# A change to a kernel

A Trainium2 kernel in raw Bass. Each change is traced through the code before it is run; then its result is given, and at the end why.

## The inputs

The reference program's inputs, by name, type and shape:

~~~text
L0_attn_a_x: float32 [4, 1024, 128]
L0_attn_a_Wqkv: float32 [384, 128]
L0_attn_a_bqkv: float32 [384]
L0_attn_a_Wo: float32 [128, 128]
L0_attn_a_bo: float32 [128]
L0_attn_b_W_in: float32 [2, 512, 128]
L0_attn_b_conv_w: float32 [2, 256, 4]
L0_attn_b_conv_b: float32 [2, 256]
L0_attn_b_W_x: float32 [2, 40, 256]
L0_attn_b_W_dt: float32 [2, 256, 8]
L0_attn_b_b_dt: float32 [2, 256]
L0_attn_b_A_log: float32 [2, 256, 16]
L0_attn_b_D: float32 [2, 256]
L0_attn_b_W_out: float32 [2, 128, 256]
L0_ffn_gate_weight: float32 [8, 128]
L0_ffn_shared_gate_up: float32 [1876, 128]
L0_ffn_shared_down: float32 [128, 938]
L0_ffn_experts_gate_up: float32 [8, 1876, 128]
L0_ffn_experts_down: float32 [8, 128, 938]
~~~

## The kernel

This version passes the check below. Parts that the changes do not touch are left out, as marked.

~~~python
from contextlib import ExitStack
import concourse.bass as bass
from concourse import mybir
import numpy as np
F32 = mybir.dt.float32
BF16 = mybir.dt.bfloat16
I32 = mybir.dt.int32
U32 = mybir.dt.uint32
ALU = mybir.AluOpType
ACT = mybir.ActivationFunctionType
AX = mybir.AxisListType
ds = bass.ds
P = 128
B, T, D = 4, 1024, 128
NT = B * T // P
TPB = T // P
EPS = 1e-5
H, HD = 16, 8
HG = 32 // HD
NG = H // HG
NW = P // 32
# ... lines 22 to 36 stand in the diff
QUARTERS = 4
IN_FLIGHT = 8
LATE = 2
COMBINED = 6
COMBINE_AFTER = 4
ROW = D + 1
NL, DI, NS, TAPS, RANK = 2, 256, 16, 4, 8
HALF = DI // P
STREAMS = 2
XR = 2 * NS + RANK
SEG = 512
def wait(eng, sem, value):
    if isinstance(value, int) and value <= 0:
        return
    eng.wait_ge(sem, value)
def hybrid_block_kernel(nc, a, out):
    ctx = ExitStack()
    with ctx:
        def sb(name, shape, dt=F32, scope=ctx):
            return scope.enter_context(nc.sbuf_tensor(name, shape, dt))
        def sem(name, scope=ctx):
# ... lines 58 to 64 stand in the diff
        row_stats = sb("row_stats", [P, NT, 6])
        apart = sb("apart", [P, NT])
        ones_tile = sb("ones_tile", [P, NT])
        all_ones = sb("all_ones", [P, P])
        before = sb("before", [P, P])
        ahead = sb("ahead", [P, E])
        tile_number = sb("tile_number", [P, SLOTS])
        tile_start = sb("tile_start", [P, SLOTS])
        token_row = sb("token_row", [P, 2 * NT], I32)
        nobody = sb("nobody", [P, ROW], I32)
        routed = [nc.dram_tensor(f"routed_{n}", (SLOTS * P, ROW), F32, kind="Internal").ap() for n in range(2)]
        expert_out = [nc.dram_tensor(f"expert_out_{n}", (2 * B * T + P, D), F32, kind="Internal").ap() for n in range(2)]
        x_in = sem("x_in")
        small_in = sem("small_in")
        experts_in = sem("experts_in")
        prefilled = sem("prefilled")
        def load_x(sp):
            x_d = a["x"].rearrange("(t p) d -> p t d", p=P)
            x_s = X[:].rearrange("p (t d) -> p t d", d=D)
# ... lines 84 to 94 stand in the diff
                sp.dma_start(dst[:], a[name]).then_inc(experts_in, 16)
            for n in range(E, -1, -1):
                load_expert(sp, n, experts_in)
        lodgers_in = sem("lodgers_in")
        row_summed = sem("row_summed")
        s_out = sem("s_out")
        summed = [0]
# ... lines 102 to 108 stand in the diff
            sp.wait_ge(s_nobody, 16)
            for dst in routed:
                sp.dma_start(dst.rearrange("(t p) r -> p t r", p=P), nobody[:].bitcast(F32).unsqueeze(1).to_broadcast([P, SLOTS, ROW])).then_inc(prefilled, 16)
        def row_sums(dve, t):
            dve.bn_stats(row_stats[:, ds(t, 1), :], X[:, ds(t * D, D)]).then_inc(row_summed, 1)
        def whole(x):
            return x
        def variances(dve, s_stats, s_var, of=whole, nth=1):
# ... lines 117 to 125 left out
            dve.scalar_tensor_tensor(gap, gap, 0.25, gap, ALU.mult, ALU.mult).then_inc(s_stats, 1)
            dve.wait_ge(s_stats, nth * 2)
            dve.tensor_tensor(var, var, gap, ALU.add).then_inc(s_var, 1)
        def inverses(dve, s_std, s_rstd, nth=1, of=whole):
            dve.wait_ge(s_std, nth)
            dve.reciprocal(of(rstd[:]), of(rstd[:])).then_inc(s_rstd, 1)
            dve.wait_ge(s_rstd, nth)
        def deviations(act, s_var, s_std, nth=1, of=whole):
            act.wait_ge(s_var, nth)
            act.activation(of(rstd[:]), of(rstd[:]), ACT.Sqrt).then_inc(s_std, 1)
        def layernorm(dve, dst, t):
            return dve.tensor_scalar(dst, X[:, ds(t * D, D)], mean[:, ds(t, 1)], rstd[:, ds(t, 1)], ALU.subtract, ALU.mult)
        def attention():
            scope = ExitStack()
            with scope:
                def tb(name, shape, dt=F32):
                    return sb(name, shape, dt, scope)
                def ts(name):
                    spent.append(sem("at_" + name, scope))
                    return spent[-1]
# ... lines 146 to 165 left out
                own = tb("own", [P, 2, 2, P])
                ysum = tb("ysum", [P, P])
                yT = tb("yT", [P, P])
                score_ps = scope.enter_context(nc.psum_tensor("score_ps", [P, NG, SEG], F32))
                turn_ps = scope.enter_context(nc.psum_tensor("turn_ps", [P, NG, P], F32))
                pv_ps = scope.enter_context(nc.psum_tensor("pv_ps", [P, 2, SEG], F32))
                qkv_ps = scope.enter_context(nc.psum_tensor("qkv_ps", [P, SEG], F32))
# ... lines 173 to 204 left out
                with nc.Block() as block:
                    @block.sync
                    def _(sp):
# ... lines 208 to 213 left out
                    def _(pool):
                        pool.wait_ge(small_in, SMALL)
                        def body(n, r):
# ... lines 217 to 236 left out
                    def _(act):
# ... lines 238 to 242 left out
                        def body(n, r):
# ... lines 244 to 288 left out
                    def _(dve):
# ... lines 290 to 298 left out
                        def body(n, r):
# ... lines 300 to 357 left out
                    def _(pe):
                        pe.wait_ge(small_in, SMALL)
                        spread_count, mask_count, turned_count = (pe.alloc_register(x) for x in ("spread_count", "mask_count", "turned_count"))
                        def products(r, half):
                            for g in range(half * NG // 2, (half + 1) * NG // 2):
                                for w in range(NW):
                                    for odd in range(2):
                                        mm = pe.matmul(pv_ps[32 * g:32 * g + 32, odd, 0:2 * P].rearrange("p (j c) -> p j c", j=2)[:, :, 32 * w:32 * w + 32],
# ... lines 366 to 369 left out
                        def v_of(r, windows, at):
                            for w in windows:
                                for odd in range(2):
                                    mm = pe.matmul(qkv_ps[64 * odd:64 * odd + 64, (at + w % 2) * P:(at + w % 2 + 1) * P], xnT[:, r % B, 32 * w:32 * w + KW],
                                                   wqkvT[:, 2 * D:3 * D], start=True, stop=True)
                            return mm
                        def body(n, r):
                            if alive(n, r + 1):
# ... lines 378 to 385 left out
                                for w in range(NW):
                                    for g in range(NG):
                                        mm = pe.matmul(score_ps[32 * w:32 * w + 32, g, 0:HG * KW], qT[32 * g:32 * g + 32, s, 32 * w:32 * w + 32],
# ... lines 389 to 396 left out
                            if alive(n, r - 1):
# ... lines 398 to 401 left out
                                for g in range(NG):
                                    mm = pe.transpose(turn_ps[:, g, :], probs[:, s, 2 * g:2 * g + 2, :].rearrange("p h k -> p (h k)"), ident[:])
                                mm.then_inc(s_turn, 1)
                            if alive(n, r + 2):
# ... lines 406 to 410 left out
                                mm = v_of(r + 2, (0, 1), 2)
                                mm.then_inc(s_qkv, 1)
                            if alive(n, r - 1):
# ... lines 414 to 417 left out
                                for g in range(NG):
                                    mm = pe.transpose(turn_ps[:, g, :], probs[:, s, H // 2 + 2 * g:H // 2 + 2 * g + 2, :].rearrange("p h k -> p (h k)"), ident[:])
                                mm.then_inc(s_turn, 1)
# ... lines 421 to 424 left out
                            if alive(n, r - 1):
# ... lines 426 to 429 left out
                                pe.wait_ge(s_turned, 2 * t + 2 if isinstance(t, int) else turned_count)
# ... lines 431 to 439 left out
                        run(pe.Fori, body)
        def ffn(n):
            scope = ExitStack()
            with scope:
                def tb(name, shape, dt=F32):
                    return sb(f"f{n}_" + name, shape, dt, scope)
                def ts(name):
# ... lines 447 to 455 stand in the diff
                        return sb(f"f{n}_" + name, shape, dt, inner)
                    scratch = tb("scratch", [P, LATE * SEG])
                    probs, rest, chosen, taken = (scratch[:, k * NT * E:(k + 1) * NT * E].rearrange("p (t e) -> p t e", e=E) for k in range(4))
                    top = tb("top", [P, NT])
                    next_top = tb("next_top", [P, NT])
                    red = tb("red", [P, NT])
                    many = tb("many", [P, max(E * NT, SLOTS * E)])
# ... lines 463 to 474 left out
                    place_i = tb("place_i", [P, 2, NT], I32)
                    expert_f = tb("expert_f", [P, SLOTS])
                    weights_at = tb("weights_at", [P, SLOTS // UNROLL + 1, UNROLL], I32)
                    xin = tb("xin", [P, 2, ROW])
# ... lines 479 to 511 stand in the diff
                                chunk(g, c, follows)
                                if isinstance(g, int):
                                    after(g, c)
                        group(groups[0], False)
# ... lines 516 to 520 left out
                    EARLY_GROUPS, LATE_GROUPS = range(GROUPS - LATE), range(GROUPS - LATE, GROUPS)
                    def run(fori, body, before=lambda m: None):
                        def turn(m):
                            before(m)
                            for i in range(UNROLL):
                                body(m * UNROLL + i, i % 2, i)
# ... lines 527 to 530 left out
                    def exists(t):
                        return not isinstance(t, int) or 0 <= t < SLOTS
                    with nc.Block() as block:
                        @block.vector
                        def _(dve):
                            count = [0]
                            def own(ins):
                                count[0] += 1
                                ins.then_inc(s_r, 1)
                                dve.wait_ge(s_r, count[0])
                            def per_token(x):
                                return x.unsqueeze(2).to_broadcast([P, NT, E])
                            variances(dve, s_stats, s_var)
# ... lines 544 to 550 stand in the diff
                            logits = xt_ps[:, 0:NT * E].rearrange("p (t e) -> p t e", e=E)
                            def shift():
                                dve.wait_ge(s_logit, 1)
                                own(dve.tensor_reduce(red[:], logits, AX.X, ALU.max))
                                dve.tensor_tensor(probs, logits, per_token(red[:]), ALU.subtract).then_inc(s_shift, 1)
                            def choose(it, best, choice):
                                own(dve.tensor_reduce(best[:], it[:], AX.X, ALU.max))
                                own(dve.tensor_tensor(chosen, it[:], per_token(best[:]), ALU.is_equal))
# ... lines 559 to 578 left out
                            def count_tiles():
                                dve.wait_ge(s_count, 1)
                                own(dve.tensor_copy(sums[:], count_ps[:, 1]))
                                for e in range(E):
                                    ins = dve.tensor_tensor_scan(upto[:, :, e], ones_tile[:], sums[:, :, e], 0.0, ALU.mult, ALU.add)
# ... lines 584 to 600 left out
                            def find_experts():
# ... lines 602 to 607 left out
                                full = SLOTS // UNROLL
                                by_turn = expert_f[:, 0:full * UNROLL].rearrange("p (m i) -> p m i", i=UNROLL)
                                dve.tensor_copy(weights_at[:, 0:full, :], by_turn)
                                dve.tensor_copy(weights_at[:, full, 0:SLOTS % UNROLL], expert_f[:, full * UNROLL:SLOTS]).then_inc(s_route, 1)
                            router = [normalise, choose_first, choose_second, shares, lambda: None, count_tiles, find_places, find_experts]
                            def chunk(g, c, follows):
# ... lines 614 to 618 left out
                                dve.tensor_tensor(acts[c % 2][w], gates[w, c % 2, :], up_half, ALU.mult).then_inc(s_hS, 1)
                                if follows and c == 2:
                                    end(g - 1)
                            def end(g):
                                dve.wait_ge(s_tS, g + 1)
                                dve.tensor_tensor(X[:, ds(g * SEG, SEG)], X[:, ds(g * SEG, SEG)], ta_ps[:], ALU.add).then_inc(s_xS, 1)
                            def beside(g, c):
                                if g == 0:
                                    if c + 2 < GROUPS:
                                        normalise_rows(c + 2)
                                    elif c == NC - 1:
                                        shift()
# ... lines 631 to 647 stand in the diff
                                    dve.wait_ge(s_back, k + 1)
                                    dve.tensor_copy(back_to[:, 1 - s:2 - s], back[:, 1 - s:2 - s])
                                    dve.wait_ge(s_down, t)
                                    dve.tensor_copy(yout[:, 1 - s, :], y_ps[:, 0:D]).then_inc(s_y, 1)
                            run(dve.Fori, body)
                            SHARES = [(j, g, w) for c in range(QUARTERS) for g, w in ((G0, w0), (G1, w1)) for j in range(c * NT // QUARTERS, (c + 1) * NT // QUARTERS)]
                            def combine(first, stop):
                                final = []
                                for j, g, w in SHARES[first:stop]:
# ... lines 657 to 659 left out
                                    ins = dve.scalar_tensor_tensor(X[:, j * D:(j + 1) * D], g[:, j, :], w[:, j:j + 1], X[:, j * D:(j + 1) * D],
                                                                   ALU.mult, ALU.add)
                                ins.then_inc(s_sum, 1)
# ... lines 663 to 675 left out
                        def _(act):
                            deviations(act, s_var, s_std)
                            def copy_columns(g):
                                act.wait_ge(s_turn, g + 1)
                                act.activation(cols[:, g * SEG:(g + 1) * SEG], (ta_ps, tb_ps)[g % 2][:], ACT.Copy).then_inc(s_cols, 1)
# ... lines 681 to 687 left out
                            def chunk(g, c, follows):
# ... lines 689 to 691 left out
                                act.activation(gates[chunk_rows(c), c % 2, :], up_ps[0:P if c < NC - 1 else ITAIL, 2 * (c % 2), :], ACT.Silu).then_inc(s_gS, 1)
                                if follows and c == 0:
                                    copy_out(g - 1)
                            def copy_out(g):
                                act.wait_ge(s_dS, g * NC + NC)
                                wait(act, s_tS, g)
                                act.activation(out_cols[:], y_ps[:], ACT.Copy).then_inc(s_yS, 1)
                            shared(act.Fori, chunk, copy_out, EARLY_GROUPS, beside)
                            act.wait_ge(s_route, 1)
                            act.activation(late_cols[:], cols[:, LATE_GROUPS[0] * SEG:GROUPS * SEG], ACT.Copy).then_inc(s_late, 1)
                            def next_columns(t, s):
                                act.wait_ge(s_tx, t + 1)
                                act.activation(xT[:, s, :], xt_ps[:, 0:P], ACT.Copy).then_inc(s_xT2, 1)
                            def body(t, s, i):
# ... lines 706 to 724 stand in the diff
                        @block.tensor
                        def _(pe):
                            pe.wait_ge(experts_in, EXPERTS_IN)
                            def turn(g):
# ... lines 729 to 735 stand in the diff
                                for t in range(g * GROUP, (g + 1) * GROUP):
                                    mm = pe.matmul(xt_ps[:, t * E:(t + 1) * E], cols[:, t * P:(t + 1) * P], gateT[:], start=True, stop=True)
                                if g == GROUPS - 1:
                                    mm.then_inc(s_logit, 1)
                            def beside(g, c):
                                if g == 0:
                                    if c + 1 < GROUPS:
                                        turn(c + 1)
# ... lines 744 to 748 left out
                            def chunk(g, c, follows):
                                k = g * NC + c
                                tokens = late_cols[:, (g - LATE_GROUPS[0]) * SEG:(g - LATE_GROUPS[0] + 1) * SEG] if isinstance(g, int) and g in LATE_GROUPS else cols[:, ds(g * SEG, SEG)]
                                wait(pe, s_hS, k - 1)
                                if c < NC - 1:
# ... lines 754 to 760 stand in the diff
                                elif follows:
                                    down(g - 1, NC - 1)
                                if follows and c == 1:
                                    turn_out(g - 1)
                            def down(g, c):
# ... lines 766 to 768 left out
                                pe.wait_ge(s_hS, g * NC + (c + 1))
                                pe.matmul(y_ps[:], experts[w, DOWN_AT + c * D:DOWN_AT + (c + 1) * D], acts[c % 2][w], start=(c == 0), stop=(c == NC - 1), skip_group_check=True).then_inc(s_dS, 1)
                            def turn_out(g):
                                pe.wait_ge(s_yS, g + 1)
                                wait(pe, s_xS, g)
                                for i in range(GROUP):
                                    mm = pe.transpose(ta_ps[:, i * P:(i + 1) * P], out_cols[:, i * P:(i + 1) * P], ident[:])
                                mm.then_inc(s_tS, 1)
                            def end(g):
                                down(g, NC - 1)
                                turn_out(g)
                            turn(0)
                            pe.wait_ge(s_cols, 1)
# ... lines 782 to 791 stand in the diff
                                if not isinstance(m, int) or m > 0:
                                    where[-1] = nc.tensor.snap(tile_before, min_val=0, max_val=(E - 1) * EXPERT)
                                found_tiles = UNROLL if not isinstance(m, int) or m < SLOTS // UNROLL else SLOTS % UNROLL
                                _, found = nc.values_load_multi_w_load_instructions(weights_at[0:1, ds(m, 1), 0:found_tiles], engines=[mybir.EngineType.PE], min_val=0, max_val=(E - 1) * EXPERT)
                                where.update(enumerate(found))
                            def turn_in(t, s):
                                pe.wait_ge(s_xin[s], (t - s) * 8 + 16)
                                pe.transpose(xt_ps[:, 0:P], xin[:, s, 0:D], ident[:]).then_inc(s_tx, 1)
# ... lines 800 to 838 stand in the diff
                            pe.wait_ge(s_late, 1)
                            pe.wait_ge(s_y, SLOTS)
                            shared(pe.Fori, chunk, end, LATE_GROUPS)
                        @block.sync
                        def _(sp):
                            if n == 0:
                                for used in spent:
                                    sp.sem_clear(used)
# ... lines 847 to 849 left out
                            for k in range(IN_FLIGHT):
                                sp.wait_ge(s_sent[k], 2 * NT // IN_FLIGHT * 16)
                            def load(k, s):
                                wait(sp, s_back, k - 1)
                                wait(sp, s_tx, k - 1)
                                sp.dma_start(xin[:, s, :], routed[n][ds(k * P, P), :]).then_inc(s_xin[s], 16)
# ... lines 856 to 859 left out
                            for q in range(2):
                                sp.wait_ge(s_home[q], (SLOTS + 1 - q) // 2 * 16)
                            for c in range(QUARTERS):
                                for q, g in enumerate((G0, G1)):
                                    j = slice(c * NT // QUARTERS, (c + 1) * NT // QUARTERS)
                                    sp.dma_start(g[:, j, :],
                                                 expert_out[n][q * B * T:(q + 1) * B * T, :].rearrange("(t p) d -> p t d", p=P)[:, j, :]).then_inc(s_g[c], 16)
                            if n == 1:
                                for c in range(QUARTERS):
                                    j = slice(c * NT // QUARTERS, (c + 1) * NT // QUARTERS)
                                    sp.wait_ge(s_sum, -(-2 * j.stop // COMBINED))
                                    if c == QUARTERS - 1:
                                        sp.wait_ge(s_xS, GROUPS)
                                    sp.dma_start(out.rearrange("(t p) d -> p t d", p=P)[:, j, :], X[:].rearrange("p (t d) -> p t d", d=D)[:, j, :]).then_inc(s_out, 16)
                                sp.wait_ge(s_out, 16 * QUARTERS)
# ... lines 875 to 885 stand in the diff
                            pool.wait_ge(s_route, 1)
                            for k in range(2 * NT):
# ... lines 888 to 894 stand in the diff
                                pool.reg_add(result, result, 1)
                                if not isinstance(k, int):
                                    pool.reg_mov(stored, (k + s) * 8)
                                pool.wait_ge(s_route, 1)
                                pool.wait_ge(s_y, result)
# ... lines 900 to 909 stand in the diff
                def tb(name, shape, dt=F32):
                    return sb("m_" + name, shape, dt, scope)
                def ts(name):
                    return sem("m_" + name, scope)
                C = T // SEG
                HIST = TAPS - 1
                RING, DECAYS, B_RING, C_RING, SEEN = 4, 8, 4, 2, 4
# ... lines 917 to 941 left out
                xT = lodge(at, B * T)
                at += B * T
                hT = lodge(at, STREAMS * T).rearrange("p (s t) -> p s t", s=STREAMS)
# ... lines 945 to 962 left out
                ps = scope.enter_context(nc.psum_tensor("m_ps", [P, 8, SEG], F32))
                Y = ps[:, 0:2, :]
                PB = ps[:, 2:2 + B_RING, :]
                PC = ps[:, 2 + B_RING, :]
                SIDE = ps[:, 7, :]
# ... lines 968 to 975 left out
                s_drive, s_decay, s_c_sb, s_state, s_seen, s_y = ts("drive"), ts("decay"), ts("c_sb"), ts("state"), ts("seen"), ts("y")
                first_weights = [(in_wT[:], "m_inT"), (taps[:], "m_taps"), (conv_b[:], "m_conv_b"), (skip[:], "m_skip"), (decay[:], "m_A_log")]
                weights = [(gateT_w[:], "m_gateT"),
# ... lines 979 to 1001 left out
                def run(fori, prepare, step, beside=lambda j: None):
# ... lines 1003 to 1008 left out
                    with fori(0, B // STREAMS) as p:
                        with fori(0, C) as c:
                            turn = p * C + c
                            where = lambda bs, m: p * (STREAMS * TPB * m) + c * (SEG // P * m) + bs * TPB * m
# ... lines 1013 to 1020 left out
                with nc.Block() as block:
                    @block.sync
                    def _(sp):
# ... lines 1024 to 1028 left out
                    def _(pe):
                        pe.sem_inc(s_acc, SEEN)
                        pe.sem_inc(s_turn, 2)
                        def turn(j):
                            pe.wait_ge(s_xT, j + 1)
                            pe.wait_ge(s_ln, j + 1)
                            for i in range(SEG // P):
                                mm = pe.transpose(ps[:, 4 + j % 2, i * P:(i + 1) * P], xn[:, j % 2, i * P:(i + 1) * P], ident[:])
                            mm.then_inc(s_turn, 1)
# ... lines 1038 to 1049 left out
                        def prepare(n, l, s, unit, turn, c):
# ... lines 1051 to 1054 left out
                            if n == ROWS_AT:
                                pe.wait_ge(s_silu, unit + 1)
                                for h in range(HALF):
                                    mm = pe.matmul(SIDE[0:XR], x_w[:, l * HALF + h, :], u(s)[:, h, :], start=(h == 0), stop=(h == HALF - 1))
# ... lines 1059 to 1063 left out
                        def accumulate(g, n):
                            pe.wait_ge(s_seen, g + (RING + 1))
                            for h in range(HALF):
                                mm = pe.matmul(Y[:, h, :], ident[:], seen[:, n % SEEN, h, :], start=False, stop=(n == NS - 1), skip_group_check=True)
                            mm.then_inc(s_acc, 1)
                        def step(n, i, unit, turn, c, where):
# ... lines 1070 to 1095 left out
                            if n == HEAD - 1 and where:
# ... lines 1097 to 1099 left out
                                if bl < NL - 1:
                                    for h in range(HALF):
                                        mm = pe.matmul(SIDE, out_w[:, bl * HALF + h, :], z(bs)[:, h, :], start=(h == 0), stop=(h == HALF - 1))
# ... lines 1103 to 1109 left out
                    def _(act):
# ... lines 1111 to 1114 left out
                        def columns(j):
                            s, c, q = chunk_of(j)
                            at = (s * B + q) * SEG
                            act.wait_ge(s_turn, j + 3)
                            act.activation(xT[:, at:at + SEG], ps[:, 4 + j % 2, :], ACT.Copy).then_inc(s_xT, 1)
# ... lines 1120 to 1191 left out
                    def _(pool):
# ... lines 1193 to 1214 left out
                    def _(dve):
# ... lines 1216 to 1221 left out
                        def beside(j):
                            dve.wait_ge(s_turn, j + 1)
                            dve.wait_ge(s_added, j + 1)
                            for i in range(SEG // P):
                                ins = layernorm(dve, xn[:, j % 2, i * P:(i + 1) * P], j * (SEG // P) + i)
# ... lines 1227 to 1258 left out
                        def step(n, i, unit, turn, c, where):
# ... lines 1260 to 1270 left out
                            for h in range(HALF):
                                dve.wait_ge(s_state, g * 2 + (h + (DECAYS - 2) * HALF + 1))
                                dve.tensor_tensor(drive[:, n % 2, h, :], delta_u[:, s, h, :], PB[:, n % B_RING, :], ALU.mult).then_inc(s_drive, 1)
                            dve.wait_ge(s_seen, g + 1)
                            for h in range(HALF):
                                dve.wait_ge(s_drive, g * 2 + (h + B_RING * HALF + 1))
                                dve.wait_ge(s_decay, g * 2 + (h + 1))
                                dve.tensor_tensor_scan(state[:, n % RING, h, :], dA[:, n % DECAYS, h, :], drive[:, n % 2, h, :], first[:, s, h, n:n + 1], ALU.mult, ALU.add).then_inc(s_state, 1)
                            if n == HEAD - 1 and where:
                                before_, bl, bs = ending(i, unit)
                                if bl == NL - 1:
                                    dve.wait_ge(s_side, side_out(before_) + 1)
                                    dve.tensor_tensor(X[:, ds(where(bs, P), SEG)], X[:, ds(where(bs, P), SEG)], SIDE, ALU.add).then_inc(s_side_read, 1)
# ... lines 1284 to 1294 left out
def lay_out(v):
    f = lambda n: np.asarray(v[n], np.float32)
    c = np.ascontiguousarray
    o = {}
    o["x"] = c(f("L0_attn_a_x").reshape(B * T, D))
    o["wqkvT"] = c(f("L0_attn_a_Wqkv").T)
# ... lines 1301 to 1313 stand in the diff
    o["m_inT"] = c(w_in[:, :DI].transpose(2, 0, 1).reshape(D, NL * DI))
    o["m_gateT"] = c(w_in[:, DI:].transpose(2, 0, 1).reshape(D, NL * DI))
    o["m_taps"], o["m_conv_b"] = chan(f("L0_attn_b_conv_w")), chan(f("L0_attn_b_conv_b"))
    w_x = f("L0_attn_b_W_x")
    o["m_xT"] = chan(np.concatenate([w_x[:, RANK:], w_x[:, :RANK]], 1).transpose(0, 2, 1))
    o["m_dtT"] = c(f("L0_attn_b_W_dt").transpose(2, 0, 1).reshape(RANK, NL * DI))
# ... lines 1320 to 1350 left out
~~~

## The check

Each version is built for the chip and then run in the instruction-level simulator with its race detector on. The run must end, and the outputs must be finite and agree with the reference within bounds. A version can fail by a data race, a semaphore race, a deadlock, NaN or inf, wrong values, a read of memory that it has not written, or a refusal by the build. The simulator fills memory that was never written with NaN and refuses most reads of bytes that still belong to an earlier tile.

## Change 1, to the kernel above

~~~diff
--- before.py
+++ after.py
@@ -22,15 +22,14 @@
 KW = 64
 MASKED = -1e30
 E, I = 8, 938
-GU = 2 * I
-IA = 512
-IB = I - IA
-CA, CB = IA // P, -(-IB // P)
-ITAIL = IB - (CB - 1) * P
-NC = CA + CB
+NC = -(-I // P)
+FULL = (NC - 1) * P
+ITAIL = I - FULL
+TAIL_AT = 64
+TAIL = TAIL_AT + ITAIL
+GU = 2 * FULL + TAIL
 EXPERT = GU + NC * D
-SHARED_TAIL = 64
-SHARED_GU = 2 * (NC - 1) * P + SHARED_TAIL + ITAIL
+CA = 4
 LODGERS = 8
 SLOTS = 2 * NT + E - 1
 UNROLL = 4
@@ -58,7 +57,7 @@
             return scope.enter_context(nc.semaphore(name))
         X = sb("X", [P, NT * D])
         ident = sb("ident", [P, P])
-        experts = sb("experts", [P, E * EXPERT + SHARED_GU + NC * D])
+        experts = sb("experts", [P, (E + 1) * EXPERT])
         gateT = sb("gateT", [P, E])
         mean = sb("mean", [P, NT])
         rstd = sb("rstd", [P, NT])
@@ -84,11 +83,7 @@
             for n in range(4):
                 sp.dma_start(x_s[:, n * 8:(n + 1) * 8, :], x_d[:, n * 8:(n + 1) * 8, :]).then_inc(x_in, 16)
         def load_expert(sp, n, done):
-            at, width, tail = n * EXPERT, SHARED_GU if n == E else GU, SHARED_TAIL if n == E else 0
-            sp.dma_start(experts[:, at:at + width], a["gate_up"][:, n * GU:n * GU + width]).then_inc(done, 16)
-            body = experts[:, at + width:at + width + NC * D]
-            sp.dma_start(body[:, 0:(NC - 1) * D], a["down"][:, n * (NC - 1) * D:(n + 1) * (NC - 1) * D]).then_inc(done, 16)
-            sp.dma_start(body[tail:tail + ITAIL, (NC - 1) * D:NC * D], a["down_tail"][:, n * D:(n + 1) * D]).then_inc(done, 16)
+            sp.dma_start(experts[:, n * EXPERT:(n + 1) * EXPERT], a["experts"][:, n * EXPERT:(n + 1) * EXPERT]).then_inc(done, 16)
         def load_experts(sp):
             sp.dma_start(gateT[:], a["gateT"]).then_inc(experts_in, 16)
             for dst, name in shapes:
@@ -102,7 +97,7 @@
         spent = []
         shapes = [(ones_tile, "ones_tile"), (all_ones, "all_ones"), (before, "before"), (ahead, "ahead"),
                   (tile_number, "tile_number"), (tile_start, "tile_start"), (token_row, "token_row")]
-        EXPERTS_IN = 16 * (1 + len(shapes) + 3 * (E + 1))
+        EXPERTS_IN = 16 * (1 + len(shapes) + E + 1)
         s_nobody = sem("s_nobody")
         def prefill(sp):
             sp.dma_start(nobody[:], a["nobody"]).then_inc(s_nobody, 16)
@@ -447,9 +442,10 @@
                     return sem(f"f{n}_" + name, scope)
                 def pb(name, shape):
                     return inner.enter_context(nc.psum_tensor(f"f{n}_" + name, shape, F32))
-                rows = tb("rows", [P, NT, 2, ROW])
+                rows = tb("rows", [P, 2, NT, ROW])
                 cols = tb("cols", [P, NT * P])
-                G0, G1 = rows[:, :, 0, 0:D], cols[:].rearrange("p (t d) -> p t d", d=D)
+                G0, G1 = rows[:, 0, :, 0:D], cols[:].rearrange("p (t d) -> p t d", d=D)
+                weights = rows[:, 1].rearrange("p t r -> p (t r)")[:, 0:2 * GU].rearrange("p (s f) -> p s f", s=2)
                 inner = ExitStack()
                 with inner:
                     def tb(name, shape, dt=F32):
@@ -479,33 +475,35 @@
                     back = tb("back", [P, 2], I32)
                     back_to = tb("back_to", [P, 2], I32)
                     xT = tb("xT", [P, 2, P])
-                    gated = tb("gated", [P, I])
-                    inner_h = tb("inner_h", [P, I])
-                    hTA = tb("hTA", [P, 2, CA * P])
-                    hTB = tb("hTB", [P, CB * P])
+                    gated = tb("gated", [P, NC * P])
+                    hT = tb("hT", [P, 2, NC * P])
+                    out_cols = tb("out_cols", [P, SEG])
                     yout = tb("yout", [P, 2, D])
                     up_ps = pb("up_ps", [P, 4, SEG])
                     ta_ps, tb_ps, xt_ps, y_ps = (pb(x, [P, SEG]) for x in ("ta_ps", "tb_ps", "xt_ps", "y_ps"))
+                    GATE_A, UP_A, GATE_B, UP_B = (up_ps[:, k, :] for k in range(4))
+                    A, B_, Z = slice(0, CA * P), slice(CA * P, FULL), slice(FULL, NC * P)
+                    WB, WZ = FULL - CA * P, slice(FULL - CA * P, FULL - CA * P + P)
+                    GATE_Z, LOW, HIGH = up_ps[0:ITAIL, 2, WZ], slice(0, ITAIL), slice(TAIL_AT, TAIL)
                     s_stats, s_var, s_std, s_rstd = ts("stats"), ts("var"), ts("std"), ts("rstd")
                     s_ln, s_turn, s_cols, s_logit = ts("ln"), ts("turn"), ts("cols"), ts("logit")
                     s_r, s_shift, s_rexp, s_taken, s_count, s_route = (ts(x) for x in ("r", "shift", "rexp", "taken", "count", "route"))
                     s_copied, s_sent = ts("copied"), [ts(f"sent{k}") for k in range(IN_FLIGHT)]
                     s_xin, s_tx, s_xT2 = [ts("xin0"), ts("xin1")], ts("tx"), ts("xT")
-                    s_upA, s_upB, s_gA, s_gB, s_hA, s_hB = (ts(x) for x in ("upA", "upB", "gA", "gB", "hA", "hB"))
-                    s_tA, s_tB, s_cA, s_cB, s_down, s_y = (ts(x) for x in ("tA", "tB", "cA", "cB", "down", "y"))
+                    s_upA, s_upB, s_gA, s_gB, s_gZ, s_hA, s_hB = (ts(x) for x in ("upA", "upB", "gA", "gB", "gZ", "hA", "hB"))
+                    s_weights, s_down, s_y = (ts(x) for x in ("weights", "down", "y"))
                     s_upS, s_gS, s_hS, s_dS = (ts(x) for x in ("upS", "gS", "hS", "dS"))
                     s_yS, s_tS, s_xS, s_late, s_sum = (ts(x) for x in ("yS", "tS", "xS", "late", "sum"))
                     s_back, s_home, s_g = ts("back"), [ts("home0"), ts("home1")], [ts(f"g{c}") for c in range(QUARTERS)]
                     GROUP = SEG // P
                     GROUPS = NT // GROUP
                     COUNT_AFTER = 4
-                    gates = hTA
-                    acts = [gated[:, 0:SEG], inner_h[:, 0:SEG]]
-                    out_cols = hTB
+                    gates = gated[:].rearrange("p (k t) -> p k t", k=2)
+                    acts = [hT[:, 0, 0:SEG], hT[:, 1, 0:SEG]]
                     late_cols = scratch
-                    GU_AT, DOWN_AT = E * EXPERT, E * EXPERT + SHARED_GU
+                    GU_AT, DOWN_AT = E * EXPERT, E * EXPERT + GU
                     def chunk_rows(c):
-                        return slice(0, P) if c < NC - 1 else slice(SHARED_TAIL, SHARED_TAIL + ITAIL)
+                        return slice(0, P) if c < NC - 1 else HIGH
                     def shared(fori, chunk, end, groups, after=lambda g, c: None):
                         def group(g, follows):
                             for c in range(NC):
@@ -544,7 +542,7 @@
                             inverses(dve, s_std, s_rstd)
                             def normalise_rows(g):
                                 for t in range(g * GROUP, (g + 1) * GROUP):
-                                    ins = layernorm(dve, rows[:, t, 0, 0:D], t)
+                                    ins = layernorm(dve, rows[:, 0, t, 0:D], t)
                                 ins.then_inc(s_ln, 1)
                             normalise_rows(0)
                             normalise_rows(1)
@@ -631,17 +629,18 @@
                                 else:
                                     router[c]()
                             shared(dve.Fori, chunk, end, EARLY_GROUPS, beside)
+                            own(dve.memset(hT[:, :, Z], 0.0))
                             def body(t, s, i):
                                 if exists(t):
-                                    wait(dve, s_tA, t)
                                     dve.wait_ge(s_gA, t + 1)
-                                    dve.tensor_tensor(inner_h[:, 0:IA], gated[:, 0:IA], up_ps[:, 1, 0:IA], ALU.mult).then_inc(s_hA, 1)
+                                    dve.tensor_tensor(hT[:, s, A], gated[:, A], UP_A, ALU.mult).then_inc(s_hA, 1)
                                     dve.wait_ge(s_xin[s], (t - s) * 8 + 16)
                                     wait(dve, s_y, t - 1)
                                     dve.tensor_copy(back[:, s:s + 1], xin[:, s, D:ROW].bitcast(I32)).then_inc(s_back, 1)
-                                    wait(dve, s_tB, t)
                                     dve.wait_ge(s_gB, t + 1)
-                                    dve.tensor_tensor(inner_h[:, IA:I], gated[:, IA:I], up_ps[:, 3, 0:IB], ALU.mult).then_inc(s_hB, 1)
+                                    dve.tensor_tensor(hT[:, s, B_], gated[:, B_], UP_B[:, 0:WB], ALU.mult)
+                                    dve.wait_ge(s_gZ, t + 1)
+                                    dve.tensor_tensor(hT[HIGH, s, Z], gated[HIGH, Z], up_ps[HIGH, 2, WZ], ALU.mult).then_inc(s_hB, 1)
                                 if exists(t - 1):
                                     k = t - 1
                                     wait(dve, s_home[1 - s], (k - (1 - s)) * 8)
@@ -706,19 +705,13 @@
                                 if exists(t):
                                     wait(act, s_hA, t)
                                     act.wait_ge(s_upA, t + 1)
-                                    act.activation(gated[:, 0:IA], up_ps[:, 0, 0:IA], ACT.Silu).then_inc(s_gA, 1)
-                                if exists(t - 1):
-                                    act.wait_ge(s_tB, t)
-                                    act.activation(hTB[:, 0:(CB - 1) * P], tb_ps[:, 0:(CB - 1) * P], ACT.Copy)
-                                    act.activation(hTB[0:ITAIL, (CB - 1) * P:CB * P], tb_ps[0:ITAIL, (CB - 1) * P:CB * P], ACT.Copy).then_inc(s_cB, 1)
-                                if exists(t):
+                                    act.activation(gated[:, A], GATE_A, ACT.Silu).then_inc(s_gA, 1)
+                                    if exists(t + 1):
+                                        next_columns(t + 1, 1 - s)
                                     wait(act, s_hB, t)
                                     act.wait_ge(s_upB, t + 1)
-                                    act.activation(gated[:, IA:I], up_ps[:, 2, 0:IB], ACT.Silu).then_inc(s_gB, 1)
-                                    if exists(t + 1):
-                                        next_columns(t + 1, 1 - s)
-                                    act.wait_ge(s_tA, t + 1)
-                                    act.activation(hTA[:, s, :], ta_ps[:], ACT.Copy).then_inc(s_cA, 1)
+                                    act.activation(gated[:, B_], GATE_B[:, 0:WB], ACT.Silu).then_inc(s_gB, 1)
+                                    act.activation(gated[HIGH, Z], GATE_Z, ACT.Silu).then_inc(s_gZ, 1)
                             next_columns(0, 0)
                             run(act.Fori, body)
                             shared(act.Fori, chunk, copy_out, LATE_GROUPS)
@@ -729,7 +722,7 @@
                                 wait(pe, s_cols, g - 1)
                                 pe.wait_ge(s_ln, g + 1)
                                 for i in range(GROUP):
-                                    mm = pe.transpose((ta_ps, tb_ps)[g % 2][:, i * P:(i + 1) * P], rows[:, g * GROUP + i, 0, 0:D], ident[:])
+                                    mm = pe.transpose((ta_ps, tb_ps)[g % 2][:, i * P:(i + 1) * P], rows[:, 0, g * GROUP + i, 0:D], ident[:])
                                 mm.then_inc(s_turn, 1)
                             def logits(g):
                                 pe.wait_ge(s_cols, g + 1)
@@ -754,7 +747,7 @@
                                     for bank, at in ((0, c * P), (1, (NC - 1 + c) * P)):
                                         mm = pe.matmul(up_ps[:, 2 * (c % 2) + bank, :], experts[:, GU_AT + at:GU_AT + at + P], tokens, start=True, stop=True)
                                 else:
-                                    mm = pe.matmul(up_ps[0:SHARED_TAIL + ITAIL, 2 * (c % 2), :], experts[:, DOWN_AT - SHARED_TAIL - ITAIL:DOWN_AT], tokens, start=True, stop=True)
+                                    mm = pe.matmul(up_ps[0:TAIL, 2 * (c % 2), :], experts[:, DOWN_AT - TAIL:DOWN_AT], tokens, start=True, stop=True)
                                 mm.then_inc(s_upS, 1)
                                 if c:
                                     down(g, c - 1)
@@ -782,10 +775,14 @@
                             shared(pe.Fori, chunk, end, EARLY_GROUPS, beside)
                             def columns(where, rows, at, width):
                                 return experts[0:rows, where + at:where + at + width] if isinstance(where, int) else experts[0:rows, ds(where + at, width)]
-                            def up(t, s, half, at, width, where):
-                                for bank, off in ((2 * half, 0), (2 * half + 1, I)):
-                                    mm = pe.matmul(up_ps[:, bank, 0:width], xT[:, s, :], columns(where, P, off + at, width), start=True, stop=True)
+                            def up(t, s, chunks):
+                                for c in chunks:
+                                    bank, col = (0, c * P) if c < CA else (2, (c - CA) * P)
+                                    for k, at in ((0, c * P), (1, FULL + c * P)):
+                                        mm = pe.matmul(up_ps[:, bank + k, col:col + P], weights[:, s, at:at + P], xT[:, s, :], start=True, stop=True)
                                 return mm
+                            def up_tail(s):
+                                return pe.matmul(up_ps[0:TAIL, 2, WZ], weights[:, s, 2 * FULL:GU], xT[:, s, :], start=True, stop=True)
                             where = {}
                             tile_before = pe.alloc_register(f"f{n}_tile_before")
                             def find(m):
@@ -800,39 +797,27 @@
                             def body(t, s, i):
                                 if exists(t):
                                     pe.wait_ge(s_xT2, t + 1)
+                                    pe.wait_ge(s_weights, t + 1)
                                     wait(pe, s_hA, t)
-                                    up(t, s, 0, 0, IA, where[i]).then_inc(s_upA, 1)
-                                if exists(t - 1):
-                                    pe.wait_ge(s_hB, t)
-                                    wait(pe, s_cB, t - 1)
-                                    for c in range(CB):
-                                        w = P if c < CB - 1 else ITAIL
-                                        mm = pe.transpose(tb_ps[0:w, c * P:(c + 1) * P], inner_h[:, IA + c * P:IA + c * P + w], ident[:])
-                                    mm.then_inc(s_tB, 1)
-                                if exists(t):
-                                    up(t, s, 1, IA, IB, where[i]).then_inc(s_upB, 1)
+                                    up(t, s, range(CA)).then_inc(s_upA, 1)
                                     if exists(t + 1):
                                         turn_in(t + 1, 1 - s)
-                                    wait(pe, s_cA, t)
-                                    pe.wait_ge(s_hA, t + 1)
-                                    for c in range(CA):
-                                        mm = pe.transpose(ta_ps[:, c * P:(c + 1) * P], inner_h[:, c * P:(c + 1) * P], ident[:])
-                                    mm.then_inc(s_tA, 1)
+                                    wait(pe, s_hB, t)
+                                    up(t, s, range(CA, NC - 1))
+                                    up_tail(s).then_inc(s_upB, 1)
                                 if exists(t - 1):
                                     wait(pe, s_y, t - 1)
-                                    pe.wait_ge(s_cB, t)
-                                    pe.wait_ge(s_cA, t)
+                                    pe.wait_ge(s_hA, t)
+                                    pe.wait_ge(s_hB, t)
                                     for c in range(NC):
-                                        w = P if c < NC - 1 else ITAIL
-                                        lhs = hTA[0:w, 1 - s, c * P:(c + 1) * P] if c < CA else hTB[0:w, (c - CA) * P:(c - CA + 1) * P]
-                                        rhs = columns(where[i - 1], w, GU + c * D, D)
-                                        mm = pe.matmul(y_ps[:, 0:D], lhs, rhs, start=(c == 0), stop=(c == NC - 1))
+                                        rhs = columns(where[i - 1], P, GU + c * D, D)
+                                        mm = pe.matmul(y_ps[:, 0:D], hT[:, 1 - s, c * P:(c + 1) * P], rhs, start=(c == 0), stop=(c == NC - 1))
                                     mm.then_inc(s_down, 1)
                                 if i == UNROLL - 1 and exists(t):
                                     pe.reg_mov(tile_before, where[i])
                             pe.wait_ge(s_route, 1)
                             if n:
-                                pe.wait_ge(lodgers_in, 16 * 3 * LODGERS)
+                                pe.wait_ge(lodgers_in, 16 * LODGERS)
                             turn_in(0, 0)
                             pe.wait_ge(s_xS, GROUPS - LATE)
                             run(pe.Fori, body, find)
@@ -875,11 +860,11 @@
                         @block.gpsimd
                         def _(pool):
                             for q in range(2):
-                                pool.tensor_copy(rows[:, :, q, D:ROW].bitcast(I32), token_row[:, q * NT:(q + 1) * NT].unsqueeze(2))
+                                pool.tensor_copy(rows[:, q, :, D:ROW].bitcast(I32), token_row[:, q * NT:(q + 1) * NT].unsqueeze(2))
                             for g in range(NT // GROUP):
                                 pool.wait_ge(s_ln, g + 1)
                                 of = slice(g * GROUP, (g + 1) * GROUP)
-                                ins = pool.tensor_copy(rows[:, of, 1, 0:D], rows[:, of, 0, 0:D])
+                                ins = pool.tensor_copy(rows[:, 1, of, 0:D], rows[:, 0, of, 0:D])
                             ins.then_inc(s_copied, 1)
                             pool.wait_ge(s_copied, 1)
                             pool.wait_ge(prefilled, 32)
@@ -888,7 +873,7 @@
                                 j, q = divmod(k, 2)
                                 wait(pool, s_sent[k % IN_FLIGHT], k // IN_FLIGHT * 16)
                                 pool.indirect_dma_start(routed[n], bass.IndirectOffsetOnAxis(ap=place_i[:, q, j:j + 1].bitcast(U32), axis=0),
-                                                        rows[:, j, q, :], None).then_inc(s_sent[k % IN_FLIGHT], 16)
+                                                        rows[:, q, j, :], None).then_inc(s_sent[k % IN_FLIGHT], 16)
                             result, stored = (pool.alloc_register(f"f{n}_{x}") for x in ("result", "stored"))
                             pool.reg_mov(result, 0)
                             def home(k, s):
@@ -900,10 +885,29 @@
                                 wait(pool, s_home[1 - s], (k + s) * 8 if isinstance(k, int) else stored)
                                 pool.indirect_dma_start(expert_out[n], bass.IndirectOffsetOnAxis(ap=back_to[:, s:s + 1].bitcast(U32), axis=0),
                                                         yout[:, s, :], None).then_inc(s_home[s], 16)
-                            home(0, 0), home(1, 1)
-                            with pool.Fori(1, SLOTS // 2) as m:
-                                home(m * 2, 0), home(m * 2 + 1, 1)
-                            home(SLOTS - 1, 0)
+                            for k in range(IN_FLIGHT):
+                                pool.wait_ge(s_sent[k], 2 * NT // IN_FLIGHT * 16)
+                            if n:
+                                pool.wait_ge(lodgers_in, 16 * LODGERS)
+                            else:
+                                pool.wait_ge(experts_in, EXPERTS_IN)
+                            def fetch(t, s, where):
+                                wait(pool, s_upB, t - 1)
+                                pool.tensor_copy(weights[:, s, :], experts[:, ds(where, GU)]).then_inc(s_weights, 1)
+                            def turn(m):
+                                found_tiles = UNROLL if not isinstance(m, int) or m < SLOTS // UNROLL else SLOTS % UNROLL
+                                _, found = nc.values_load_multi_w_load_instructions(weights_at[0:1, ds(m, 1), 0:found_tiles], engines=[mybir.EngineType.Pool], min_val=0, max_val=(E - 1) * EXPERT)
+                                for i, where in enumerate(found):
+                                    t = m * UNROLL + i
+                                    fetch(t, i % 2, where)
+                                    if not isinstance(t, int) or t >= 2:
+                                        home(t - 2 - i % 2, i % 2)
+                            turn(0)
+                            with pool.Fori(1, SLOTS // UNROLL) as m:
+                                turn(m)
+                            turn(SLOTS // UNROLL)
+                            for t in range(SLOTS - 2, SLOTS):
+                                home(t - t % 2, t % 2)
         def mamba():
             scope = ExitStack()
             with scope:
@@ -1301,13 +1305,14 @@
     o["bqkv"] = c(f("L0_attn_a_bqkv").reshape(3, D).T)
     o["woT"] = c(f("L0_attn_a_Wo").T)
     o["bo"] = c(f("L0_attn_a_bo").reshape(1, D))
-    gu = f("L0_ffn_experts_gate_up").transpose(2, 0, 1).reshape(D, E * GU)
-    gate, up = np.split(f("L0_ffn_shared_gate_up").T, 2, 1)
-    full, space = (NC - 1) * P, np.zeros((D, SHARED_TAIL - ITAIL), np.float32)
-    o["gate_up"] = np.concatenate([gu, gate[:, :full], up[:, :full], gate[:, full:], space, up[:, full:]], 1)
-    dn = np.concatenate([f("L0_ffn_experts_down"), f("L0_ffn_shared_down")[None]]).transpose(0, 2, 1)
-    o["down"] = c(dn[:, :(NC - 1) * P].reshape(E + 1, NC - 1, P, D).transpose(2, 0, 1, 3).reshape(P, -1))
-    o["down_tail"] = c(dn[:, (NC - 1) * P:].transpose(1, 0, 2).reshape(ITAIL, -1))
+    gate_up = np.concatenate([f("L0_ffn_experts_gate_up"), f("L0_ffn_shared_gate_up")[None]]).transpose(0, 2, 1)
+    gate, up = np.split(gate_up, 2, 2)
+    space = np.zeros((E + 1, D, TAIL_AT - ITAIL), np.float32)
+    down = np.concatenate([f("L0_ffn_experts_down"), f("L0_ffn_shared_down")[None]]).transpose(0, 2, 1)
+    full = down[:, :FULL].reshape(E + 1, NC - 1, P, D).transpose(0, 2, 1, 3).reshape(E + 1, P, FULL)
+    tail = np.zeros((E + 1, P, D), np.float32)
+    tail[:, TAIL_AT:TAIL] = down[:, FULL:]
+    o["experts"] = c(np.concatenate([gate[..., :FULL], up[..., :FULL], gate[..., FULL:], space, up[..., FULL:], full, tail], 2).transpose(1, 0, 2).reshape(P, -1))
     o["gateT"] = c(f("L0_ffn_gate_weight").T)
     chan = lambda x: c(x.reshape(NL, HALF, P, -1).transpose(2, 0, 1, 3).reshape(P, -1))
     w_in = f("L0_attn_b_W_in")
~~~

### Trace

1. The hunks, in order.
   - Constants: NC = ceil(938/128) = 8, FULL = 896, ITAIL = 42, TAIL = 106, GU = 1898, EXPERT = 2922.
   - `experts` becomes (E+1)*EXPERT, and each expert is loaded by one DMA. EXPERTS_IN drops to one count per expert.
   - `rows` is reordered to [P, 2, NT, ROW], and `weights` is a view of its second half.
   - `inner_h`, `hTA` and `hTB` go. `hT` and `out_cols` come, and `gated` widens. Slices of `up_ps` get names, and s_gZ and s_weights are new.
   - DVE, ACT and PE tile bodies produce hidden values already transposed, so the transposes through `ta_ps`/`tb_ps` vanish.
   - Pool copies each tile's weights, and the `home` calls are interleaved with the fetches.
   - `lay_out` builds one "experts" array.

2. Host layout. Widths are 896 + 896 + 42 + 22 + 42 + 896 + 128 = 2922 = EXPERT. Down starts at 1898 = GU. The tail's down rows lie at partitions 64..105, with zeros elsewhere. The shared expert sits at 8*2922, which is `GU_AT`, and `DOWN_AT - TAIL` is its offset 1792. This agrees with `up_tail`'s `2 * FULL:GU`.

3. Load counts. `load_expert` now increments once for each of 9 experts, and EXPERTS_IN counts E + 1. `lodgers_in` is waited at 16*8. The lines that issue the lodger loads are left out. With one increment per call, 8 calls match.

4. Does `weights` fit, and is it free? 2*1898 = 3796 floats against 32*129 = 4128, contiguous per partition. Its earlier bytes are read by the scatter DMAs. Pool waits `s_sent[k]` for all 8 semaphores at 8*16 before any fetch, so those reads are finished. G0 is rows[:, 0], and G1 is `cols`; neither overlaps.

5. Weight slots. `fetch(t)` waits `s_upB >= t - 1`. For t = 2 that is 1, so tile 0's `up` and `up_tail` are complete. For t = 70 it is 69, so tile 68 has finished, the last user of slot 0. PE waits `s_weights >= t + 1`. `experts` is ready because Pool waits experts_in, or lodgers_in in the second pass. The largest start, 20454, plus 1898 stays inside 26298. Pool reads only SBUF, so the copy is legal. `weights_at` is behind `s_route`; 17 turns of 4 and one of 3 give 71 tiles.

6. PE up products. `up_ps[:, bank + k, col:col + P]` takes four 128-column pieces in banks 0 and 1, three in banks 2 and 3, and the tail at columns 384..511 of bank 2. Each is a single start/stop matmul. A later start clears bits, not data, so finished pieces survive. Banks 0 and 1 are reused after `s_hA >= t`, and banks 2 and 3 after `s_hB >= t`. Each follows the ACT read through gA, gB and gZ.

7. Tail operands. ACT reads `up_ps[0:42, 2, 384:512]` and writes `gated[64:106, 896:1024]`. DVE reads gated and PSUM, both at 64..105, and writes hT there: one PSUM input. DVE's bank 2 read comes after s_gZ, so ACT is not reading that bank. While ACT reads bank 2, DVE may read bank 3; these are different banks.

8. Is any byte of hT unwritten at the down product? `hT[:, s, Z]` is read over all 128 partitions. `own(dve.memset(hT[:, :, Z], 0.0))` covers both slots, and DVE reaches s_hB only afterwards. A and B_ are written on all partitions. `acts` use only columns 0..511, so the memset touches nothing still read. B_ has no increment of its own, but the Z product after it on DVE's strict queue carries s_hB.

9. Reuse of hT. DVE body(t) writes slot s, last read by the down product of tile t-2. In body(t-1) DVE waited `s_down >= t - 1`, which covers it. The PE down in body(t) waits s_hA and s_hB at t, so tile t-1 is whole.

10. xT and xt_ps. ACT writes xT[1-s] for t+1 after s_tx reaches t+2. That transpose follows `up_tail` of t-1 on PE, where matmuls complete in order. It overwrites xt_ps only after PE waited `s_xT2 >= t + 1`. This closes both reuses.

11. Circular waits? PE body(t) needs fetch(t), which follows home(t-3) on Pool. That needs s_y >= t-2, from DVE body(t-2) and the PE down of body(t-2). Neither needs fetch(t). At t = 3, home(0) needs only bodies up to 1. At the end, homes 69 and 70 follow all fetches, and PE's last body needs no weights. No cycle forms.

12. The `home` argument. The earlier calls pass the tile itself: home(1, 1) waits `s_home[0] >= (k + s) * 8` = 16. Now `home(t - 2 - i % 2, i % 2)` gives home(0, 1) for tile 1, waiting for 8. Tile 3 waits for 24, where tiles 0 and 2 together make 32. Tile 69 waits for 552 against 560. Even tiles keep multiples of 16. On silicon this is a real weakness: the Trainium skill's DMA page says an intermediate count does not show that data has landed. If the simulator adds a DMA's 16 at once, 8 is reached only by tile 0's completion and 24 only by tile 2's, since tile 0 leaves 16. The order of scatters then stays the same. The yout and back_to reuse waits on DVE, `(k - (1 - s)) * 8`, remain full multiples, as do SP's final waits. Only the scatter-against-scatter order on expert_out hangs on the partial count.

13. Late groups. PE waits `s_y >= SLOTS`, so gates and acts in gated and hT are no longer read by tiles. Before the tile loop, `s_xS >= GROUPS - LATE` ends the early use of gated, hT and up_ps. out_cols is now a buffer of its own.

14. Space. experts grows by 176 floats and the tile buffers by 172, 1392 bytes together. The total cannot be formed, as many allocations are left out.

15. Weighing. Values, slots and banks close. The chief risk is the half-count wait in step 12, which would be a data race on expert_out if increments are modelled one engine at a time. Next comes unseen space. The riskiest new access otherwise is Pool's write over rows[:, 1], closed by the `s_sent` loop before the first fetch. The forecast leans to a pass, with a race as the alternative.

Verdict before the run: it passes the check (chance of passing: 66 in 100).

### Result

The version failed with a semaphore race.

~~~text
SemaphoreRace: Pool (I-4945) waits for semaphore $185 f0_home0 >= 8, which can be met part-way through Pool (I-4933) (incremented it to 16): on hardware the wait may pass before all of it has landed.
~~~

## Trying a fix

Step 12 found it: I-4945 is likely tile 1's scatter, issued through `home(0, 1)`, whose wait on f0_home0 >= 8 passes midway through I-4933, tile 0's increment to 16. Passing the tile itself restores full multiples; the closing loop's tile 69 has the same slip.

~~~diff
--- before.py
+++ after.py
@@ -902,5 +902,5 @@
                                     fetch(t, i % 2, where)
                                     if not isinstance(t, int) or t >= 2:
-                                        home(t - 2 - i % 2, i % 2)
+                                        home(t - 2, i % 2)
                             turn(0)
                             with pool.Fori(1, SLOTS // UNROLL) as m:
@@ -908,5 +908,5 @@
                             turn(SLOTS // UNROLL)
                             for t in range(SLOTS - 2, SLOTS):
-                                home(t - t % 2, t % 2)
+                                home(t, t % 2)
         def mamba():
             scope = ExitStack()
~~~

Tiles 1, 3 and 69 now wait for 16, 32 and 560, the full sums of the even scatters before them, and even tiles keep their counts. Each awaited scatter is already issued, so no deadlock is added, and no space or semaphore changes. The remaining risk is a second fault further on that the first one hid, in the left-out lines, the fetch registers or the lodger space. Chance of passing: 77 in 100.

The patched version passed the check.

The run confirms that the patched waits clear the reported race and that no second fault shows in the check; the patched version was not run on a chip. It cures the fault: each odd tile waits for the whole of the even scatters before it, as the kernel did before the change. Nothing of the change is given up. Both edited lines were run together, so the pass does not show what either does alone.

## Why change 1 failed

The deciding rule is in the message and in the Trainium skill's DMA page: only the full 16 of a DMA shows that all its data landed, so a threshold inside that increment does not show that this DMA's data has landed.

Before the change these lines were protected because the first argument of `home` was the tile itself, whose sum with its slot is always even; times 8, that gives whole multiples of 16.

On a chip the early wait can pass. Whether an output suffers is unclear: the exposed order is scatter against scatter on `expert_out`, harmful only if both write the same row and that row is read later.

The trace in hindsight. Step 12 reached the right line and the right numbers. It then excused them with "If the simulator adds a DMA's 16 at once", an assumption that nothing printed supports. The check lists a semaphore race as a failure of its own, so the order of events in one simulated run could not close the question.

The printed code showed a fault before the run. The removed calls `home(1, 1)` and `home(m * 2 + 1, 1)` pass the tile, and the same step cited the rule that an intermediate count does not show that data has landed.

Step 15 also chose the wrong kind, "a data race on expert_out", and ranked a certain mismatch as merely possible. The half count is in the program on every schedule, and the checker names it at the wait, with no need for overlapping writes. The space numbers, 176 and 172 floats, recount correctly, and the patched version's pass fits the trace's finding that no cycle forms.

To carry over. When calls that compute DMA semaphore thresholds are moved into a new loop, evaluate the threshold for odd and even slots. On a semaphore that only DMAs raise, each by 16, a value that is not a multiple of 16 falls inside one DMA's increment. Unless something else already orders that DMA's completion before the wait, the wait can pass before its data has landed, whatever order one simulated run would give.
